# A change to a kernel

A Trainium2 kernel in raw Bass. Each change is traced through the code before it is run; then its result is given, and at the end why.

## The inputs

From the reference program:

~~~python
kernel_name = 'mk_lm_tower_d1_tok_ids256_r4_841f17'
~~~

The reference program's inputs, by name, type and shape:

~~~text
x: int32 [32, 128]
itok_BS_0_255: int32 [32, 128]
itok_BS_0_511: int32 [32, 128]
itok_BS_0_127: int32 [32, 128]
itok_BS_0_63: int32 [32, 128]
itok_BS_0_3: int32 [32, 128]
L0_tok_E_et: float32 [64, 16]
L0_tok_E_fc: float32 [64, 16]
L0_tok_E_sc: float32 [128, 16]
L0_tok_E_of: float32 [128, 16]
L0_tok_E_tt: float32 [64, 16]
L0_tok_E_rc: float32 [4, 16]
L0_tok_W: float32 [64, 96]
L0_tok_b: float32 [64]
L0_tok_gamma: float32 [64]
L0_tok_beta: float32 [64]
L0_attn_Q: float32 [8, 64, 64]
L0_attn_E: float32 [8, 64, 64]
L0_ffn_gamma: float32 [64]
L0_ffn_beta: float32 [64]
L0_ffn_Wr: float32 [64, 8]
L0_ffn_br: float32 [8]
L0_ffn_W1: float32 [8, 64, 128]
L0_ffn_b1: float32 [8, 128]
L0_ffn_W2: float32 [8, 128, 64]
L0_ffn_b2: float32 [8, 64]
~~~

## The kernel

This version passes the check below. Parts that the changes do not touch are left out, as marked.

~~~python
from contextlib import ExitStack
import concourse.bass as bass
from concourse import mybir
P = 128
ALU = mybir.AluOpType
ACT = mybir.ActivationFunctionType
AX = mybir.AxisListType
F32 = mybir.dt.float32
F16 = mybir.dt.float16
BF16 = mybir.dt.bfloat16
I32 = mybir.dt.int32
RMAX = bass.bass_isa.ReduceOp.max
class Steps:
    def __init__(self, eng, sem, base=0, per_iteration=None):
        self.eng, self.sem, self.base, self.n, self.per = eng, sem, base, 0, per_iteration
    def done(self, instruction):
        instruction.then_inc(self.sem, 1)
        self.n += 1
    def settle(self):
        self.eng.wait_ge(self.sem, self.base + self.n)
    def close(self):
        assert self.per is None or self.n == self.per, (self.n, self.per)
def lm_tower(nc, idx, tables, W, b, gamma, beta, Q, E, fgamma, fbeta, Wr, br, W1, b1, W2, b2, out):
    B, S = idx[0].shape
    N = B * S
    NT = N // P
    TG = 4
    NG = NT // TG
    GC = TG * P
    TR = 2 * TG
    D, KW = W.shape
    EMB = KW // len(tables)
    H = Q.shape[0]
    NX, _, FH = W1.shape
    HP = H // 2
    NC = 4
    EPS = 1e-5
    LIFT = (16.0, 1024.0, 1024.0)
# ... lines 39 to 41 left out
    with ExitStack() as ctx:
        def sb(name, shape, dt=F32):
            return ctx.enter_context(nc.sbuf_tensor(name, shape, dt))
        def sem(name):
            return ctx.enter_context(nc.semaphore(name))
        bank = [ctx.enter_context(nc.psum_tensor(f"bank{i}", [P, 512], F32)) for i in range(8)]
        ident = sb("ident", [P, P])
        ident16 = sb("ident16", [P, P], F16)
        fold = sb("fold", [P, D])
# ... lines 51 to 59 left out
        hid = sb("hid", [P, NX, GC])
# ... lines 61 to 91 left out
        down = sb("down", [P, 3])
# ... lines 93 to 95 left out
        w1_hi = sb("w1_hi", [P, NX, FH], F16)
        w1_lo = sb("w1_lo", [P, NX, FH], F16)
        wr_hi = sb("wr_hi", [P, NX], F16)
        wr_lo = sb("wr_lo", [P, NX], F16)
        b1_f = sb("b1_f", [FH, NX])
# ... lines 101 to 118 left out
        xT = sb("xT", [P, N], F16)
# ... lines 120 to 131 left out
        rT = sb("rT", [P, GC])
# ... lines 133 to 143 left out
        both = sb("both", [P, TR, NX])
# ... lines 145 to 180 left out
        back_ready = sem("back_ready"); h2_stats = sem("h2_stats")
# ... lines 182 to 186 left out
        hid_done = sem("hid_done"); hid_ready = sem("hid_ready"); w_done = sem("w_done")
        hw_ready = sem("hw_ready"); y_part = sem("y_part"); y_done = sem("y_done")
        yT_ready = sem("yT_ready"); fin_done = sem("fin_done"); res_ready = sem("res_ready")
        block = ctx.enter_context(nc.Block())
        N_WGT = 16 * 13
        ROUTE = 19
        OM_BANK = [0, 1, 2, 0, 1, 2, 0, 1]
        def q_bank(g, n):
            return bank[3 + n] if isinstance(g, int) and g == 0 else bank[4]
        def tiles(g):
            return bass.ds(g * TG, TG)
        def wait(eng, s, value):
            if not isinstance(value, int) or value > 0:
                eng.wait_ge(s, value)
        @block.sync
        def _(sp):
# ... lines 203 to 226 left out
            with sp.Fori(0, NG) as g:
                sp.wait_ge(res_ready, g + 1)
                sp.dma_start(out_v[:, bass.ds(g, 1), :, :].rearrange("p g t d -> p (g t) d"),
                             res_v[:, bass.ds(g, 1), :, :].rearrange("p g t d -> p (g t) d")).then_inc(s_out, 16)
            sp.wait_ge(s_out, 16 * NG)
        @block.gpsimd
        def _(pool):
            st = Steps(pool, pool_step)
            def link(ins):
                st.done(ins)
                st.settle()
            def select(a, pattern, base, slope, compare=ALU.not_equal, fill=1.0):
                link(pool.affine_select(out=a, in_=a, compare_op=compare, fill=fill, base=base, pattern=pattern,
                                        channel_multiplier=slope))
# ... lines 241 to 266 left out
            def over(a, g):
                return a[:, g * TG:(g + 1) * TG].unsqueeze(2).broadcast_to([P, TG, D])
            def embed_norm(g):
# ... lines 270 to 279 left out
                pool.tensor_tensor(h[:, g * TG:(g + 1) * TG, :], hn[:, :, :], bet[:, :].unsqueeze(1).broadcast_to([P, TG, D]),
                                   ALU.add).then_inc(h_ready, 1)
            def h_variance(g):
                lc = Steps(pool, pool_ln, (g - 2) * LN2, LN2)
                def f(k):
                    return hstats[:, g * TG:(g + 1) * TG, k]
# ... lines 286 to 301 left out
                lc.close()
                pool.tensor_tensor(var[:, g * TG:(g + 1) * TG], var[:, g * TG:(g + 1) * TG], diff[:, :], ALU.add).then_inc(var_ready, 1)
            def normal(g):
                pool.wait_ge(rstd_ready, g - 1)
                wait(pool, s_ready, g)
                wait(pool, s32_ready, g - 2)
                pool.tensor_tensor(sn[:, :, :], h[:, g * TG:(g + 1) * TG, :], over(mean, g), ALU.subtract).then_inc(sn_step, 1)
                pool.wait_ge(sn_step, g - 1)
                pool.tensor_tensor(sn[:, :, :], sn[:, :, :], over(rstd, g), ALU.mult).then_inc(sn_ready, 1)
            def keep(g, u):
                pool.wait_ge(sn_ready, g - 1)
                pool.wait_ge(a_done, (g - 1) * TG)
                pool.tensor_copy(s32[:, u, :, :], sn[:, :, :]).then_inc(s32_ready, 1)
# ... lines 315 to 340 left out
                def f(k):
                    return stats[:, x:y, k]
                def step(ins):
                    lc.done(ins)
                    lc.settle()
# ... lines 346 to 370 left out
        def _(dve):
            st = Steps(dve, dve_setup)
            def link(ins):
                st.done(ins)
                st.settle()
            def row(a):
                return a.rearrange("p a d -> p (a d)")
# ... lines 378 to 380 left out
            dve.wait_ge(s_w, 16)
            dve.tensor_reduce(w_abs[:, :], w_raw[:, :], AX.X, ALU.add, apply_absolute_value=True).then_inc(w_sum, 1)
            dve.wait_ge(s_idx, 96)
            dve.wait_ge(idx_zero, 1)
# ... lines 385 to 392 left out
            link(dve.scalar_tensor_tensor(out=w_pos[:, :], in0=w_pos[:, :], scalar=w_s[0:D, 0:1], in1=w_raw[:, :],
                                          op0=ALU.mult, op1=ALU.subtract))
            dve.tensor_tensor(w_pos[:, :], w_pos[:, :], w_raw[:, :], ALU.add).then_inc(w_ready, 1)
            dve.wait_ge(pe_embT, 5)
            dve.tensor_copy(wT[0:KW, :], bank[5][0:KW, 0:D]).then_inc(embT_ready, 1)
# ... lines 398 to 408 left out
            def one_hot(g, u):
                for c in range(NC):
                    if c == 0:
                        dve.wait_ge(spread, g * NC + 1)
                        src = bank[0][:, :]
                    else:
                        dve.wait_ge(copied, g * 3 + c)
                        src = idx_c[:, u, c, :]
                    dve.tensor_scalar(hot[:, u, c, :], src, row_id[:, c:c + 1], None, ALU.is_equal).then_inc(hot_ready, 1)
            def z_moments(g):
                dve.wait_ge(z_ready, g + 1)
                for t in range(TG):
                    tt = bass.ds(g * TG + t, 1)
                    dve.bn_stats(row(stats[:, tt, :]), row(z[:, tt, :])).then_inc(z_stats, 1)
            def scales(x, y):
                link(dve.tensor_scalar(peak_all[:, x:y], peak_all[:, x:y], 1e-30, None, ALU.max))
                link(dve.tensor_scalar(pow2[:, x:y].bitcast(I32), peak_all[:, x:y].bitcast(I32), 0x7F800000, None,
                                       ALU.bitwise_and))
                link(dve.reciprocal(up[:, x:y], pow2[:, x:y]))
                for k in range(x, y):
                    dve.tensor_scalar(up[:, k:k + 1], up[:, k:k + 1], LIFT[k], None, ALU.mult).then_inc(scale_ready, 1)
                    st.done(dve.tensor_scalar(down[:, k:k + 1], pow2[:, k:k + 1], 1.0 / LIFT[k], None, ALU.mult))
                st.settle()
            one_hot(0, 0)
            one_hot(1, 1)
            dve.wait_ge(s_wgt, N_WGT)
            dve.tensor_reduce(peak[:, 0:1], q_raw[:, :, :], AX.XY, ALU.max, apply_absolute_value=True).then_inc(s_peak, 1)
            link(dve.tensor_copy(beta_row[:, :], fb[0:D, 0:1].broadcast_to([D, P])))
            dve.wait_ge(s_amax, 1)
# ... lines 438 to 451 left out
                def f(k):
                    return stats[:, a:b, k]
# ... lines 454 to 464 left out
            def over(a, x, y):
                return a[:, x:y].unsqueeze(2).broadcast_to([P, y - x, D])
            def add_eps(x, y):
                dve.tensor_scalar(tmp[:, x:y], var[:, x:y], EPS, None, ALU.add).then_inc(batch_var, 1)
            def embed_scalars(x, y, root, n):
                dve.wait_ge(batch_sd, root)
                dve.reciprocal(rstd1[:, x:y], tmp2[:, x:y]).then_inc(ln1_ready, 1)
                dve.wait_ge(ln1_ready, n)
            def h_moments(g):
                wait(dve, h_ready, g)
                for t in range(TG):
                    tt = bass.ds(g * TG + t, 1)
                    dve.bn_stats(row(hstats[:, tt, :]), row(h[:, tt, :])).then_inc(h_stats, 1)
            def first_moments(g):
                x, y = g * TG, (g + 1) * TG
                h_moments(g)
                dve.wait_ge(h_stats, y)
                moments(hstats, mean, x, y)
                add_eps(x, y)
# ... lines 484 to 496 left out
            NA = (NG - 4) * TG
# ... lines 498 to 513 left out
            ch.settle()
            ch.done(dve.tensor_tensor(h0, z0, bet[:, :].unsqueeze(1).broadcast_to([P, TG, D]), ALU.add))
            ch.settle()
            first_moments(0)
            z_moments(NG - 3)
            first_normal(0, 2)
            dve.wait_ge(pe_bias, 1)
            link(dve.tensor_copy(b1_f[:, :], bank[7][:, 0:NX]))
            st.done(dve.tensor_tensor(b1_f[:, :], b1_f[:, :], bank[7][:, NX:2 * NX], ALU.add))
            st.done(dve.tensor_copy(br_f[:, :], bank[7][:, 2 * NX:3 * NX]))
            dve.tensor_copy(eT[:, :, :], bank[7][:, 256:256 + HP * D].rearrange("p (a d) -> p a d", d=D)).then_inc(e_ready, 1)
            first_moments(1)
            SX = 3
            def mask(g, t):
                wait(dve, a_done, (g - 1) * TG + t + 1)
                dve.wait_ge(om_done, g * TG + t + 1)
                for n in (2 * t, 2 * t + 1):
                    dve.tensor_tensor(om8[:, n, :, :], bank[5 + OM_BANK[n]][:, :].rearrange("p (h t) -> p h t", t=P),
                                      causal_q[:, :].unsqueeze(1).broadcast_to([P, HP, P]), ALU.mult).then_inc(om_ready, 1)
            def back(g):
                dve.wait_ge(back_done, g + 1)
                dve.tensor_tensor(h[:, tiles(g), :], h[:, tiles(g), :],
                                  bank[1][:, 256:512].rearrange("p (t d) -> p t d", d=D), ALU.add).then_inc(back_ready, 1)
            def sum_stats(g):
                dve.wait_ge(back_ready, g + 1)
                for t in range(TG):
                    tt = bass.ds(g * TG + t, 1)
                    dve.bn_stats(row(stats[:, tt, :]), row(h[:, tt, :])).then_inc(h2_stats, 1)
            def deviation(g):
                dve.wait_ge(sd_ready, g - 1)
                dve.reciprocal(rstd[:, tiles(g)], sd[:, tiles(g)]).then_inc(rstd_ready, 1)
            def s_lower(g):
                dve.wait_ge(s_hi_ready, g - 1)
                dve.tensor_tensor(s16[:, :, 2:4, :], sn[:, :, :].unsqueeze(2).broadcast_to([P, TG, 2, D]),
                                  s16[:, :, 0:2, :], ALU.subtract).then_inc(s_ready, 1)
            def q_lower(g, u, n):
                dve.wait_ge(qh_ready, g * HP + n + 1)
                dve.tensor_tensor(ql[:, u, n, :], q_bank(g, n)[:, :], qh[:, u, n, :], ALU.subtract).then_inc(q_used, 1)
            def expert_input(g, u):
                lc = Steps(dve, dve_ln3, g * SX, SX)
                wait(dve, xt_done, g - 1)
                wait(dve, x_ready, g - 1)
                lc.done(dve.tensor_tensor(x32[:, u, :, :], h[:, tiles(g), :],
                                          mean3[:, tiles(g)].unsqueeze(2).broadcast_to([P, TG, D]), ALU.subtract))
                lc.settle()
                lc.done(dve.tensor_tensor(x32[:, u, :, :], x32[:, u, :, :],
                                          rstd3[:, tiles(g)].unsqueeze(2).broadcast_to([P, TG, D]), ALU.mult))
                lc.settle()
                lc.done(dve.tensor_copy(x16[:, u, :, 0, :], x32[:, u, :, :]))
                lc.settle()
                lc.close()
                dve.tensor_tensor(x16[:, u, :, 1, :], x32[:, u, :, :], x16[:, u, :, 0, :],
                                  ALU.subtract).then_inc(x_ready, 1)
            def route(p, k, src):
                if k > 0:
                    dve.wait_ge(dve_gate, p * ROUTE + k)
                def wide(a):
                    return a[:, :].unsqueeze(2).broadcast_to([P, TR, NX])
                rank_w = rank[:, :].unsqueeze(1).broadcast_to([P, TR, NX])
                gates = gate16[:, bass.ds(p * TR, TR), :, :, :]
                thrice = both[:, :, :].unsqueeze(2).broadcast_to([P, TR, 3, NX])
                if k == 0:
                    dve.wait_ge(lg_done, (p + 1) * 2)
                    wait(dve, dve_gate, p * ROUTE)
                    ins = dve.scalar_tensor_tensor(out=lg[:, :, :],
                                                   in0=src[:, 256:256 + TR * NX].rearrange("p (t e) -> p t e", e=NX),
                                                   scalar=down[:, 2:3],
                                                   in1=br_f[:, :].unsqueeze(1).broadcast_to([P, TR, NX]),
                                                   op0=ALU.mult, op1=ALU.add)
                elif k == 1:
                    ins = dve.tensor_reduce(top1[:, :], lg[:, :, :], AX.X, ALU.max)
                elif k == 2:
                    ins = dve.tensor_tensor(pick[:, :, :], lg[:, :, :], wide(top1), ALU.is_equal)
                elif k in (3, 10):
                    ins = dve.tensor_tensor(pick[:, :, :], pick[:, :, :], rank_w, ALU.mult)
                elif k in (4, 11):
                    ins = dve.tensor_reduce(best[:, :], pick[:, :, :], AX.X, ALU.max)
                elif k == 5:
                    ins = dve.tensor_tensor(sel1[:, :, :], pick[:, :, :], wide(best), ALU.is_equal)
                elif k == 6:
                    ins = dve.scalar_tensor_tensor(out=lg2[:, :, :], in0=sel1[:, :, :], scalar=-3e38, in1=lg[:, :, :],
                                                   op0=ALU.mult, op1=ALU.add)
                elif k == 7:
                    ins = dve.tensor_reduce(top2[:, :], lg2[:, :, :], AX.X, ALU.max)
                elif k == 8:
                    ins = dve.tensor_tensor(gap[:, :], top2[:, :], top1[:, :], ALU.subtract)
                elif k == 9:
                    ins = dve.tensor_tensor(pick[:, :, :], lg2[:, :, :], wide(top2), ALU.is_equal)
                elif k == 12:
                    ins = dve.tensor_tensor(sel2[:, :, :], pick[:, :, :], wide(best), ALU.is_equal)
                elif k == 13:
                    ins = dve.tensor_tensor(both[:, :, :], sel1[:, :, :], sel2[:, :, :], ALU.add)
                elif k == 14:
                    ins = dve.tensor_tensor(diff2[:, :, :], sel2[:, :, :], sel1[:, :, :], ALU.subtract)
                elif k == 15:
                    dve.wait_ge(tanh_ready, p + 1)
                    ins = dve.scalar_tensor_tensor(out=diff2[:, :, :], in0=diff2[:, :, :], scalar=0.5, in1=wide(tanh),
                                                   op0=ALU.mult, op1=ALU.mult)
                elif k == 16:
                    ins = dve.scalar_tensor_tensor(out=both[:, :, :], in0=both[:, :, :], scalar=0.5,
                                                   in1=diff2[:, :, :], op0=ALU.mult, op1=ALU.add)
                elif k == 17:
                    ins = dve.tensor_copy(gates[:, :, :, 0, :], thrice)
                elif k == 18:
                    ins = dve.tensor_tensor(gates[:, :, :, 1, :], thrice, gates[:, :, :, 0, :], ALU.subtract)
                ins.then_inc(dve_gate, 1)
            def attend(g, u, first=False):
                left = NG - 1 - g if isinstance(g, int) else NG
                mask(g, 0)
                if left == 0:
                    dve.wait_ge(w1_hi_ready, 2)
                    dve.scalar_tensor_tensor(out=w1_lo[:, :, :], in0=w1_raw[:, :, :], scalar=up[:, 1:2],
                                             in1=w1_hi[:, :, :], op0=ALU.mult, op1=ALU.subtract).then_inc(w1_ready, 1)
                    dve.scalar_tensor_tensor(out=wr_lo[:, :], in0=wr_raw[:, :], scalar=up[:, 2:3],
                                             in1=wr_hi[:, :], op0=ALU.mult, op1=ALU.subtract).then_inc(w1_ready, 1)
                if left >= 1:
                    q_lower(g + 1, 1 - u, 0)
                if left >= 2:
                    deviation(g + 2)
                mask(g, 1)
                if left >= 1:
                    q_lower(g + 1, 1 - u, 1)
                if left == 1:
                    dve.wait_ge(s_amax, 2)
                    scales(1, 3)
                if left == 0:
                    dve.wait_ge(ln3_ready, 1)
                    expert_input(0, 0)
                mask(g, 2)
                if not first:
                    back(g - 1)
                if left == 0:
                    expert_input(1, 1)
                if left >= 2:
                    s_lower(g + 2)
                if left >= 1:
                    q_lower(g + 1, 1 - u, 2)
                if left >= 3:
                    h_moments(g + 3)
                mask(g, 3)
                if left >= 1:
                    q_lower(g + 1, 1 - u, 3)
                if left and not first:
                    sum_stats(g - 1)
            for n in range(HP):
                q_lower(0, 0, n)
            first_normal(1, 3)
            h_moments(2)
            attend(0, 0, first=True)
            z_moments(NG - 2)
            z_moments(NG - 1)
# ... lines 665 to 668 left out
            with dve.Fori(0, (NG - 4) // 2) as i:
                for u in (1, 0):
                    attend(i * 2 + (1 if u else 2), u)
            attend(NG - 3, 1)
            dve.wait_ge(w1_scaled, 2)
            dve.tensor_reduce(peak[:, 1:2], w1_raw[:, :, :], AX.XY, ALU.max, apply_absolute_value=True).then_inc(s_peak, 1)
            dve.tensor_reduce(peak[:, 2:3], wr_raw[:, :], AX.X, ALU.max, apply_absolute_value=True).then_inc(s_peak, 1)
            dve.wait_ge(s_b2, 96)
            link(dve.tensor_copy(b2_h[:, :], b2_raw[:, :]))
            link(dve.tensor_tensor(b2_raw[:, :], b2_raw[:, :], b2_h[:, :], ALU.subtract))
            link(dve.tensor_copy(b2_m[:, :], b2_raw[:, :]))
            link(dve.tensor_tensor(b2_raw[:, :], b2_raw[:, :], b2_m[:, :], ALU.subtract))
            dve.tensor_copy(b2_p[0:32, :], b2_h[0:32, :]).then_inc(b2_ready, 1)
            dve.tensor_copy(b2_p[32:64, :], b2_m[32:64, :]).then_inc(b2_ready, 1)
            dve.tensor_copy(b2_p[64:96, :], b2_raw[64:96, :]).then_inc(b2_ready, 1)
            link(dve.tensor_copy(rank[:, :], rank_i[:, :]))
            attend(NG - 2, 0)
            attend(NG - 1, 1)
            sum_stats(NG - 2)
            for k in range(ROUTE):
                route(0, k, bank[4])
            back(NG - 1)
            sum_stats(NG - 1)
            def finish(g):
                dve.wait_ge(fin_done, g + 1)
                dve.tensor_tensor(res[:, tiles(g), :], h[:, tiles(g), :],
                                  bank[7][:, 0:256].rearrange("p (t d) -> p t d", d=D), ALU.add).then_inc(res_ready, 1)
            def gated(g, e, first=False):
                dve.wait_ge(hid_ready, g * NX + e + 1)
                dve.wait_ge(w_done, g * NX + e + 1)
                if not first:
                    dve.wait_ge(y_part, (g - 1) * NX + e + 1)
                dve.tensor_tensor(hw[:, e, :], hid[:, e, :], bank[3 + e % 2][:, :], ALU.mult).then_inc(hw_ready, 1)
                if e == 4 and not first:
                    finish(g - 1)
            SLOTS = {6: (0, 3), 7: (3, 5), 8: (5, 7), 9: (7, 10), 10: (10, 12), 11: (12, 15), 12: (15, 17), 13: (17, 19)}
            def experts(p, first=False, more=True):
                for n in range(2 * NX):
                    gated(p * 2 + n // NX, n % NX, first and n < NX)
                    if more and n < 2:
                        expert_input(p * 2 + 2 + n, n)
                    if more and n in SLOTS:
                        for k in range(*SLOTS[n]):
                            route(p + 1, k, bank[2])
            experts(0, first=True)
            dve.wait_ge(ln3_ready, 2)
            with dve.Fori(1, NG // 2 - 1) as p:
                experts(p)
            experts(NG // 2 - 1, more=False)
            finish(NG - 1)
        @block.scalar
        def _(act):
# ... lines 721 to 727 left out
            for c in range(NC):
                act.wait_ge(pe_embT, c + 1)
                act.activation(embT[:, c, :], bank[1 + c][0:KW + 1, 0:P], ACT.Copy).then_inc(embT_ready, 1)
            def copies(g, u, first=False):
                for c in range(1, NC):
                    if not first:
                        act.wait_ge(hot_ready, (g - 2) * NC + c + 1)
                    act.wait_ge(spread, g * NC + c + 1)
                    act.activation(idx_c[:, u, c, :], bank[c][:, :], ACT.Copy).then_inc(copied, 1)
            def z_copy(g, u):
                act.wait_ge(z_done, g + 1)
                act.activation(z[:, tiles(g), :], bank[4 + u][:, 0:TG * D].rearrange("p (t d) -> p t d", d=D),
                               ACT.Copy).then_inc(z_ready, 1)
            copies(0, 0, True)
            copies(1, 1, True)
            act.wait_ge(scale_ready, 1)
            act.activation(q_hi[:, :], q_raw[:, :, :].rearrange("p h j -> p (h j)"), ACT.Copy,
                           scale=up[:, 0:1]).then_inc(q_hi_ready, 1)
            with act.Fori(1, NG // 2 - 1) as i:
                for u in range(2):
                    copies(i * 2 + u, u)
                    z_copy(i * 2 + u - 2, u)
            def root(n, x, y):
                act.wait_ge(batch_var, n)
                act.activation(tmp2[:, x:y], tmp[:, x:y], ACT.Sqrt).then_inc(batch_sd, 1)
            NA = (NG - 4) * TG
# ... lines 754 to 761 left out
            def deviation(g):
                act.wait_ge(var_ready, g - 1)
                act.activation(sd[:, tiles(g)], var[:, tiles(g)], ACT.Sqrt).then_inc(sd_ready, 1)
            def sT_copy(g, u):
                act.wait_ge(t_done, g + 1)
                wait(act, q_done, (g - 1) * HP)
                act.activation(sTm[:, u, :], bank[0][:, 0:256].bitcast(F16), ACT.Copy).then_inc(sTm_ready, 1)
                wait(act, om_done, (g - 1) * TG)
                act.activation(sTh[:, u, :], bank[0][:, 256:512].bitcast(F16), ACT.Copy).then_inc(sT_ready, 1)
                act.activation(sTl[:, u, :], bank[1][:, 0:256].bitcast(F16), ACT.Copy).then_inc(sT_ready, 1)
            def s_upper(g):
                act.wait_ge(sn_ready, g - 1)
                act.wait_ge(t_done, g)
                act.activation(s16[:, :, 0:2, :], sn[:, :, :].unsqueeze(2).broadcast_to([P, TG, 2, D]),
                               ACT.Copy).then_inc(s_hi_ready, 1)
            def q_upper(g, u, n):
                act.wait_ge(q_done, g * HP + n + 1)
                wait(act, om_done, (g - 1) * TG)
                act.activation(qh[:, u, n, :], q_bank(g, n)[:, :], ACT.Copy).then_inc(qh_ready, 1)
            def a_copy(g, t):
                act.wait_ge(a_done, g * TG + t + 1)
                wait(act, r_done, g)
                act.activation(aT[:, :, t * P:(t + 1) * P], bank[3][:, :].rearrange("p (a t) -> p a t", t=P),
                               ACT.Copy).then_inc(a_ready, 1)
            def r_copy(g):
                act.wait_ge(r_done, g + 1)
                wait(act, back_done, g)
                act.activation(rT[:, :], bank[2][:, :], ACT.Copy).then_inc(rT_ready, 1)
            def attend(g, u, first=False):
                left = NG - 1 - g if isinstance(g, int) else NG
                if left >= 1:
                    q_upper(g + 1, 1 - u, 0)
                if left >= 2:
                    deviation(g + 2)
                if not first:
                    r_copy(g - 1)
                if left >= 1:
                    q_upper(g + 1, 1 - u, 1)
                a_copy(g, 0)
                if left >= 2:
                    s_upper(g + 2)
                if left >= 1:
                    q_upper(g + 1, 1 - u, 2)
                a_copy(g, 1)
                if left >= 1:
                    q_upper(g + 1, 1 - u, 3)
                if left == 0:
                    xT_copy(0, bank[4])
                a_copy(g, 2)
                if left == 0:
                    xT_copy(1, bank[4])
                if left >= 2:
                    sT_copy(g + 2, u)
                a_copy(g, 3)
# ... lines 816 to 819 left out
            sT_copy(1, 1)
            attend(0, 0, first=True)
            root(4, NA, NT)
            act.wait_ge(pe_bias, 1)
            act.activation(w1_raw[:, :, :], w1_raw[:, :, :], ACT.Copy, scale=fg[:, 0:1]).then_inc(w1_scaled, 1)
            act.activation(wr_raw[:, :], wr_raw[:, :], ACT.Copy, scale=fg[:, 0:1]).then_inc(w1_scaled, 1)
            with act.Fori(0, (NG - 4) // 2) as i:
                for u in (1, 0):
                    attend(i * 2 + (1 if u else 2), u)
            attend(NG - 3, 1)
            attend(NG - 2, 0)
            act.wait_ge(batch_sd, 4)
            act.activation(tmp2[:, 0:1], ones[:, 0:1], ACT.Gelu)
            act.wait_ge(scale_ready, 3)
            act.activation(wr_hi[:, :], wr_raw[:, :], ACT.Copy, scale=up[:, 2:3]).then_inc(w1_hi_ready, 1)
            act.activation(w1_hi[:, :, :], w1_raw[:, :, :], ACT.Copy, scale=up[:, 1:2]).then_inc(w1_hi_ready, 1)
            def xT_copy(g, src):
                act.wait_ge(xt_done, g + 1)
                act.activation(xT[:, bass.ds(g * GC, GC)], src[:, 0:256].bitcast(F16), ACT.Copy).then_inc(xT_ready, 1)
            def tanh_gap(p):
                act.wait_ge(dve_gate, p * ROUTE + 9)
                act.activation(tanh[:, :], gap[:, :], ACT.Tanh, scale=0.5).then_inc(tanh_ready, 1)
            attend(NG - 1, 1)
            r_copy(NG - 1)
            tanh_gap(0)
            def gT_copy(g, u):
                act.wait_ge(gt_done, g + 1)
                wait(act, w_done, (g - 1) * NX)
                act.activation(gT[:, u, :], bank[7][0:96, 256:512].bitcast(F16), ACT.Copy).then_inc(gT_ready, 1)
            def yT_copy(g, u):
                act.wait_ge(y_part, (g + 1) * NX)
                wait(act, fin_done, g)
                act.activation(yT[:, :], bank[5 + u][:, :], ACT.Copy).then_inc(yT_ready, 1)
            def gelus(g, u, p, first, more):
                for e in range(NX):
                    if more and not first and u == 0 and e in (3, 5):
                        xT_copy(g + 2 + (e == 5), bank[2])
                    if more and u == 1 and e == 4:
                        tanh_gap(p + 1)
                    act.wait_ge(hid_done, g * NX + e + 1)
                    if not first:
                        act.wait_ge(hw_ready, (g - 1) * NX + e + 1)
                    act.activation(hid[:, e, :], bank[e % 2][:, :], ACT.Gelu, bias=b1_f[:, e:e + 1],
                                   scale=down[:, 1:2]).then_inc(hid_ready, 1)
                    if e == 1 and not first:
                        yT_copy(g - 1, 1 - u)
                    if (u == 0 and not first and e == 6) or (more and u == 1 and e == 7):
                        gT_copy(g + 1, 1 - u)
                if first:
                    gT_copy(0, 0)
                    xT_copy(2, bank[2])
                    xT_copy(3, bank[2])
                    gT_copy(1, 1)
            def experts(p, first=False, more=True):
                for u in range(2):
                    gelus(p * 2 + u, u, p, first and u == 0, more)
            experts(0, first=True)
            with act.Fori(1, NG // 2 - 1) as p:
                experts(p)
            experts(NG // 2 - 1, more=False)
            yT_copy(NG - 1, 1)
        @block.tensor
        def _(pe):
            pe.wait_ge(w_sum, 1)
            pe.wait_ge(s_ones, 1)
            pe.matmul(bank[0][:, 0:1], ones[0:D, :], w_abs[:, :], start=True, stop=True).then_inc(pe_wabs, 1)
            pe.wait_ge(s_id, 1)
            pe.wait_ge(s_emb, 16 * 7)
            pe.wait_ge(one_ready, 1)
            for c in range(NC):
                pe.transpose(bank[1 + c][0:KW + 1, 0:P], emb[:, c, :], ident[:, :]).then_inc(pe_embT, 1)
            pe.wait_ge(w_ready, 1)
            pe.transpose(bank[5][0:KW, 0:D], w_pos[:, :], ident[0:D, 0:D]).then_inc(pe_embT, 1)
            pe.wait_ge(embT_ready, 5)
            for c in range(NC):
                mm = pe.matmul(bank[6][:, c * D:(c + 1) * D], embT[:, c, :], wT[:, :], start=True, stop=True)
            mm.then_inc(pe_tab, 1)
            def spread_idx(g, first=False):
                for c in range(NC):
                    if not first:
                        if c == 0:
                            pe.wait_ge(hot_ready, (g - 1) * NC + 1)
                        else:
                            pe.wait_ge(copied, (g - 1) * 3 + c)
                    pe.matmul(bank[c][:, :], sel[:, c * P:(c + 1) * P],
                              idx_b[:, g * GC:(g + 1) * GC] if isinstance(g, int) else idx_b[:, bass.ds(g * GC, GC)],
                              start=True, stop=True).then_inc(spread, 1)
            def look_up(g, u):
                pe.wait_ge(hot_ready, (g + 1) * NC)
                wait(pe, z_ready, g - 1)
                for t in range(TG):
                    for c in range(NC):
                        for k in range(3):
                            mm = pe.matmul(bank[4 + u][:, t * D:(t + 1) * D], hot[:, u, c, t * P:(t + 1) * P],
                                           tab[:, c, k, :], start=(c == 0 and k == 0), stop=(c == NC - 1 and k == 2))
                mm.then_inc(z_done, 1)
            pe.wait_ge(idx_ready, 2)
            pe.wait_ge(s_sel, 1)
            spread_idx(0, True)
            spread_idx(1)
            pe.wait_ge(tab_ready, 1)
# ... lines 921 to 933 left out
            pe.matmul(bank[7][:, 2 * NX:3 * NX], beta_row[:, :], wr_raw[0:D, :], start=True, stop=False)
            pe.matmul(bank[7][:, 2 * NX:3 * NX], ones[0:1, :], br_raw[:, :], start=False, stop=True)
            for n in range(HP):
                mm = pe.transpose(bank[7][:, 256 + n * D:256 + (n + 1) * D],
                                  e_raw[:, 2 * n:2 * n + 2, :].rearrange("p h d -> p (h d)"), ident[0:D, 0:D])
            mm.then_inc(pe_bias, 1)
            look_up(NG - 2, 0)
            look_up(NG - 1, 1)
            def turn(g):
                pe.wait_ge(s_ready, g + 1)
                wait(pe, back_ready, g - 2)
                wait(pe, sT_ready, 2 * g)
                for dst, k in ((bank[0][:, 0:256], 1), (bank[0][:, 256:512], 0), (bank[1][:, 0:256], 2)):
                    for t in range(TG):
                        mm = pe.transpose(dst[:, t * 64:(t + 1) * 64].bitcast(F16),
                                          s16[:, t, k:k + 2, :].rearrange("p k d -> p (k d)"), ident16[:, :])
                mm.then_inc(t_done, 1)
            def project(g, u, n):
                pe.wait_ge(sTm_ready, g + 1)
                wait(pe, q_used, g * HP + n if not isinstance(g, int) or g > 0 else 0)
                for k, w in enumerate((q_hi, q_lo)):
                    mm = pe.matmul(q_bank(g, n)[:, :], w[:, n * P:(n + 1) * P], sTm[:, u, :],
                                   start=(k == 0), stop=(k == 1))
                mm.then_inc(q_done, 1)
            def omega(g, u, t):
                wait(pe, om_ready, g * 2 * TG + [0, 1, 3, 5][t])
                if t == 0:
                    pe.wait_ge(sT_ready, 2 * (g + 1))
                    pe.wait_ge(q_used, (g + 1) * HP)
                tt = slice(t * P, (t + 1) * P)
                for k, (sx, qx) in enumerate(((sTh, qh), (sTh, ql), (sTl, qh))):
                    for par in range(2):
                        r = slice(par * D, par * D + D)
                        mm = pe.matmul(bank[5 + OM_BANK[2 * t + par]][:, :], sx[r, u, tt], qx[r, u, :, tt],
                                       start=(k == 0), stop=(k == 2))
                mm.then_inc(om_done, 1)
            def weigh(g, u, t):
                if t == 0:
                    wait(pe, s32_ready, g - 1)
                wait(pe, a_ready, g * TG + t)
                pe.wait_ge(om_ready, (g * TG + t + 1) * 2)
                for par in range(2):
                    mm = pe.matmul(bank[3][par * D:par * D + D, :], s32[:, u, t, :],
                                   om8[:, 2 * t + par, :, :].rearrange("p a t -> p (a t)"), start=True, stop=True)
                mm.then_inc(a_done, 1)
            def mix(g):
                pe.wait_ge(a_ready, (g + 1) * TG)
                wait(pe, rT_ready, g)
                for n in range(HP):
                    o = n % 2 * D
                    mm = pe.matmul(bank[2][o:o + D, :], eT[:, n, :], aT[:, n, :], start=(n < 2), stop=(n >= 2))
                mm.then_inc(r_done, 1)
            def back(g):
                pe.wait_ge(rT_ready, g + 1)
                for t in range(TG):
                    mm = pe.matmul(bank[1][:, 256 + t * D:256 + (t + 1) * D], rT[:, t * P:(t + 1) * P], fold[:, :],
                                   start=True, stop=True)
                mm.then_inc(back_done, 1)
            def turn_x(g, u, dst):
                pe.wait_ge(x_ready, g + 1)
                wait(pe, xT_ready, g)
                for t in range(TG):
                    mm = pe.transpose(dst[:, t * 64:(t + 1) * 64].bitcast(F16),
                                      x16[:, u, t, :, :].rearrange("p k d -> p (k d)"), ident16[:, :])
                mm.then_inc(xt_done, 1)
            def logits(g, u, p, dst):
                pe.wait_ge(xT_ready, g + 1)
                wait(pe, dve_gate, p * ROUTE - (ROUTE - 1))
                for t in range(TG):
                    o = dst[:, 256 + (u * TG + t) * NX:256 + (u * TG + t + 1) * NX]
                    x = xT[:, bass.ds(g * GC + t * P, P)]
                    pe.matmul(o, x, wr_hi[:, :], start=True, stop=False)
                    mm = pe.matmul(o, x, wr_lo[:, :], start=False, stop=True)
                mm.then_inc(lg_done, 1)
            def attend(g, u, first=False):
                left = NG - 1 - g if isinstance(g, int) else NG
                omega(g, u, 0)
                if first:
                    turn(1)
                if left >= 1:
                    project(g + 1, 1 - u, 0)
                if not first:
                    mix(g - 1)
                omega(g, u, 1)
                if left >= 1:
                    project(g + 1, 1 - u, 1)
                weigh(g, u, 0)
                if not first:
                    back(g - 1)
                omega(g, u, 2)
                if left >= 1:
                    project(g + 1, 1 - u, 2)
                weigh(g, u, 1)
                if left == 0:
                    turn_x(0, 0, bank[4])
                omega(g, u, 3)
                if left >= 1:
                    project(g + 1, 1 - u, 3)
                if left == 0:
                    pe.wait_ge(w1_ready, 2)
                    logits(0, 0, 0, bank[4])
                weigh(g, u, 2)
                if left >= 2:
                    turn(g + 2)
                if left == 0:
                    turn_x(1, 1, bank[4])
                weigh(g, u, 3)
                if left == 0:
                    logits(1, 1, 0, bank[4])
            turn(0)
            pe.wait_ge(z_ready, NG)
            for n in range(HP):
                project(0, 0, n)
            pe.wait_ge(e_ready, 1)
            attend(0, 0, first=True)
            with pe.Fori(0, (NG - 4) // 2) as i:
                for u in (1, 0):
                    attend(i * 2 + (1 if u else 2), u)
            for g in range(NG - 3, NG):
                attend(g, g % 2)
            mix(NG - 1)
            back(NG - 1)
            pe.wait_ge(back_ready, NG)
            def hidden(g, e):
                wait(pe, hid_ready, g * NX + e - 1)
                rhs = xT[:, g * GC:(g + 1) * GC] if isinstance(g, int) else xT[:, bass.ds(g * GC, GC)]
                for k, w in enumerate((w1_hi, w1_lo)):
                    mm = pe.matmul(bank[e % 2][:, :], w[:, e, :], rhs, start=(k == 0), stop=(k == 1))
                mm.then_inc(hid_done, 1)
            def turn_gate(g, p):
                pe.wait_ge(dve_gate, (p + 1) * ROUTE)
                wait(pe, res_ready, g - 1)
                for t in range(TG):
                    src = gate16[:, bass.ds(g * TG + t, 1), :, :, :].rearrange("p a x y e -> p (a x y e)")
                    mm = pe.transpose(bank[7][0:96, 256 + t * 64:256 + (t + 1) * 64].bitcast(F16), src, ident16[:, :])
                mm.then_inc(gt_done, 1)
            def spread_gate(g, u, e):
                if e == 0:
                    pe.wait_ge(gT_ready, g + 1)
                wait(pe, hw_ready, g * NX + e - 1)
                pe.matmul(bank[3 + e % 2][:, :], sel_w[:, e, :], gT[:, u, :], start=True, stop=True).then_inc(w_done, 1)
            def outer(g, u, e):
                pe.wait_ge(hw_ready, g * NX + e + 1)
                o = e % 2 * D
                if e == 0:
                    wait(pe, yT_ready, g - 1)
                    pe.matmul(bank[5 + u][0:D, :], b2_p[:, :], gT[:, u, :], start=True, stop=False)
                mm = pe.matmul(bank[5 + u][o:o + D, :], w2[:, e, :], hw[:, e, :], start=(e == 1), stop=(e >= NX - 2))
                mm.then_inc(y_part, 1)
            def finish(g):
                pe.wait_ge(yT_ready, g + 1)
                for t in range(TG):
                    mm = pe.matmul(bank[7][:, t * D:(t + 1) * D], yT[:, t * P:(t + 1) * P], fold[:, :],
                                   start=True, stop=True)
                mm.then_inc(fin_done, 1)
            def experts(p, first=False, more=True):
                if first:
                    for e in range(NX):
                        hidden(0, e)
                    turn_gate(0, 0)
                for n in range(2 * NX):
                    u, e = n // NX, n % NX
                    g = p * 2 + u
                    start = first and u == 0
                    if not start:
                        hidden(g, e)
                    spread_gate(g, u, e)
                    if e >= 2:
                        outer(g, u, e - 2)
                    elif not start:
                        outer(g - 1, 1 - u, NX - 2 + e)
                    if more and n in (2, 4):
                        turn_x(g + n // 2 + 1, n // 2 - 1, bank[2])
                    if more and n in (3, 5):
                        logits(g + n // 2 + 1, n // 2 - 1, p + 1, bank[2])
                    if e == 4 and not start:
                        finish(g - 1)
                    if n == 6:
                        turn_gate(g + 1, p)
                    if more and n == 15:
                        turn_gate(g + 1, p + 1)
            pe.wait_ge(b2_ready, 3)
            pe.wait_ge(gate_zero, 1)
            experts(0, first=True)
            with pe.Fori(1, NG // 2 - 1) as p:
                experts(p)
            experts(NG // 2 - 1, more=False)
            outer(NG - 1, 1, NX - 2)
            outer(NG - 1, 1, NX - 1)
            finish(NG - 1)
_INS = ['x', 'itok_BS_0_255', 'itok_BS_0_511', 'itok_BS_0_127', 'itok_BS_0_63', 'itok_BS_0_3',
# ... lines 1125 to 1127 left out
def kernel(**inputs):
# ... lines 1129 to 1131 left out
    from concourse.bass_utils import run_bass_kernel_spmd as _run
    nc = _bacc.Bacc("TRN2", target_bir_lowering=False, num_devices=1)
    arrays, args = {}, []
    for name in _INS:
        a = _np.ascontiguousarray(inputs[name])
        arrays[f"in_{name}_dram"] = a
        args.append(nc.dram_tensor(f"in_{name}_dram", a.shape, _mybir.dt.from_np(a.dtype), kind="ExternalInput").ap())
    B, S = inputs['x'].shape
    D = inputs['L0_tok_W'].shape[0]
    out = nc.dram_tensor("out_dram", (B, S, D), _mybir.dt.float32, kind="ExternalOutput").ap()
# ... lines 1142 to 1145 left out
~~~

## The check

Each version is built for the chip and then run in the instruction-level simulator with its race detector on. The run must end, and the outputs must be finite and agree with the reference within bounds. A version can fail by a data race, a semaphore race, a deadlock, NaN or inf, wrong values, a read of memory that it has not written, or a refusal by the build. The simulator fills memory that was never written with NaN and refuses most reads of bytes that still belong to an earlier tile.

## Change 1, to the kernel above

~~~diff
--- before.py
+++ after.py
@@ -530,10 +530,10 @@
                 for n in (2 * t, 2 * t + 1):
                     dve.tensor_tensor(om8[:, n, :, :], bank[5 + OM_BANK[n]][:, :].rearrange("p (h t) -> p h t", t=P),
                                       causal_q[:, :].unsqueeze(1).broadcast_to([P, HP, P]), ALU.mult).then_inc(om_ready, 1)
-            def back(g):
+            def back(g, src):
                 dve.wait_ge(back_done, g + 1)
                 dve.tensor_tensor(h[:, tiles(g), :], h[:, tiles(g), :],
-                                  bank[1][:, 256:512].rearrange("p (t d) -> p t d", d=D), ALU.add).then_inc(back_ready, 1)
+                                  src.rearrange("p (t d) -> p t d", d=D), ALU.add).then_inc(back_ready, 1)
             def sum_stats(g):
                 dve.wait_ge(back_ready, g + 1)
                 for t in range(TG):
@@ -641,7 +641,7 @@
                     expert_input(0, 0)
                 mask(g, 2)
                 if not first:
-                    back(g - 1)
+                    back(g - 1, bank[1][:, 256:512])
                 if left == 0:
                     expert_input(1, 1)
                 if left >= 2:
@@ -687,7 +687,7 @@
             sum_stats(NG - 2)
             for k in range(ROUTE):
                 route(0, k, bank[4])
-            back(NG - 1)
+            back(NG - 1, bank[6][:, 0:256])
             sum_stats(NG - 1)
             def finish(g):
                 dve.wait_ge(fin_done, g + 1)
@@ -840,8 +840,12 @@
                 act.wait_ge(dve_gate, p * ROUTE + 9)
                 act.activation(tanh[:, :], gap[:, :], ACT.Tanh, scale=0.5).then_inc(tanh_ready, 1)
             attend(NG - 1, 1)
-            r_copy(NG - 1)
-            tanh_gap(0)
+            def gelu(g, e, first=False):
+                act.wait_ge(hid_done, g * NX + e + 1)
+                if not first:
+                    act.wait_ge(hw_ready, (g - 1) * NX + e + 1)
+                act.activation(hid[:, e, :], bank[e % 2][:, :], ACT.Gelu, bias=b1_f[:, e:e + 1],
+                               scale=down[:, 1:2]).then_inc(hid_ready, 1)
             def gT_copy(g, u):
                 act.wait_ge(gt_done, g + 1)
                 wait(act, w_done, (g - 1) * NX)
@@ -850,29 +854,27 @@
                 act.wait_ge(y_part, (g + 1) * NX)
                 wait(act, fin_done, g)
                 act.activation(yT[:, :], bank[5 + u][:, :], ACT.Copy).then_inc(yT_ready, 1)
-            def gelus(g, u, p, first, more):
-                for e in range(NX):
-                    if more and not first and u == 0 and e in (3, 5):
-                        xT_copy(g + 2 + (e == 5), bank[2])
-                    if more and u == 1 and e == 4:
+            def experts(p, first=False, more=True):
+                for n in range(2 * NX):
+                    u, e = n // NX, n % NX
+                    g = p * 2 + u
+                    start = first and u == 0
+                    if start and e == 0:
+                        gelu(0, 0, True)
+                        r_copy(NG - 1)
+                        tanh_gap(0)
+                        continue
+                    if more and n in ((5, 7) if start else (3, 5)):
+                        xT_copy(g + 2 + (n == (7 if start else 5)), bank[2])
+                    if more and n == NX + 4:
                         tanh_gap(p + 1)
-                    act.wait_ge(hid_done, g * NX + e + 1)
-                    if not first:
-                        act.wait_ge(hw_ready, (g - 1) * NX + e + 1)
-                    act.activation(hid[:, e, :], bank[e % 2][:, :], ACT.Gelu, bias=b1_f[:, e:e + 1],
-                                   scale=down[:, 1:2]).then_inc(hid_ready, 1)
-                    if e == 1 and not first:
+                    gelu(g, e, start)
+                    if start and e == 2:
+                        gT_copy(0, 0)
+                    if e == 1 and not start:
                         yT_copy(g - 1, 1 - u)
-                    if (u == 0 and not first and e == 6) or (more and u == 1 and e == 7):
+                    if n == (7 if start else 6) or (more and n == 2 * NX - 1):
                         gT_copy(g + 1, 1 - u)
-                if first:
-                    gT_copy(0, 0)
-                    xT_copy(2, bank[2])
-                    xT_copy(3, bank[2])
-                    gT_copy(1, 1)
-            def experts(p, first=False, more=True):
-                for u in range(2):
-                    gelus(p * 2 + u, u, p, first and u == 0, more)
             experts(0, first=True)
             with act.Fori(1, NG // 2 - 1) as p:
                 experts(p)
@@ -983,10 +985,10 @@
                     o = n % 2 * D
                     mm = pe.matmul(bank[2][o:o + D, :], eT[:, n, :], aT[:, n, :], start=(n < 2), stop=(n >= 2))
                 mm.then_inc(r_done, 1)
-            def back(g):
+            def back(g, dst):
                 pe.wait_ge(rT_ready, g + 1)
                 for t in range(TG):
-                    mm = pe.matmul(bank[1][:, 256 + t * D:256 + (t + 1) * D], rT[:, t * P:(t + 1) * P], fold[:, :],
+                    mm = pe.matmul(dst[:, t * D:(t + 1) * D], rT[:, t * P:(t + 1) * P], fold[:, :],
                                    start=True, stop=True)
                 mm.then_inc(back_done, 1)
             def turn_x(g, u, dst):
@@ -1005,6 +1007,12 @@
                     pe.matmul(o, x, wr_hi[:, :], start=True, stop=False)
                     mm = pe.matmul(o, x, wr_lo[:, :], start=False, stop=True)
                 mm.then_inc(lg_done, 1)
+            def hidden(g, e):
+                wait(pe, hid_ready, g * NX + e - 1)
+                rhs = xT[:, g * GC:(g + 1) * GC] if isinstance(g, int) else xT[:, bass.ds(g * GC, GC)]
+                for k, w in enumerate((w1_hi, w1_lo)):
+                    mm = pe.matmul(bank[e % 2][:, :], w[:, e, :], rhs, start=(k == 0), stop=(k == 1))
+                mm.then_inc(hid_done, 1)
             def attend(g, u, first=False):
                 left = NG - 1 - g if isinstance(g, int) else NG
                 omega(g, u, 0)
@@ -1019,7 +1027,7 @@
                     project(g + 1, 1 - u, 1)
                 weigh(g, u, 0)
                 if not first:
-                    back(g - 1)
+                    back(g - 1, bank[1][:, 256:512])
                 omega(g, u, 2)
                 if left >= 1:
                     project(g + 1, 1 - u, 2)
@@ -1040,6 +1048,7 @@
                 weigh(g, u, 3)
                 if left == 0:
                     logits(1, 1, 0, bank[4])
+                    hidden(0, 0)
             turn(0)
             pe.wait_ge(z_ready, NG)
             for n in range(HP):
@@ -1052,14 +1061,9 @@
             for g in range(NG - 3, NG):
                 attend(g, g % 2)
             mix(NG - 1)
-            back(NG - 1)
-            pe.wait_ge(back_ready, NG)
-            def hidden(g, e):
-                wait(pe, hid_ready, g * NX + e - 1)
-                rhs = xT[:, g * GC:(g + 1) * GC] if isinstance(g, int) else xT[:, bass.ds(g * GC, GC)]
-                for k, w in enumerate((w1_hi, w1_lo)):
-                    mm = pe.matmul(bank[e % 2][:, :], w[:, e, :], rhs, start=(k == 0), stop=(k == 1))
-                mm.then_inc(hid_done, 1)
+            pe.wait_ge(back_ready, NG - 1)
+            hidden(0, 1)
+            back(NG - 1, bank[6][:, 0:256])
             def turn_gate(g, p):
                 pe.wait_ge(dve_gate, (p + 1) * ROUTE)
                 wait(pe, res_ready, g - 1)
@@ -1088,15 +1092,17 @@
                 mm.then_inc(fin_done, 1)
             def experts(p, first=False, more=True):
                 if first:
-                    for e in range(NX):
-                        hidden(0, e)
+                    hidden(0, 2)
                     turn_gate(0, 0)
+                    hidden(0, 3)
                 for n in range(2 * NX):
                     u, e = n // NX, n % NX
                     g = p * 2 + u
                     start = first and u == 0
                     if not start:
                         hidden(g, e)
+                    elif 2 <= e < NX - 2:
+                        hidden(g, e + 2)
                     spread_gate(g, u, e)
                     if e >= 2:
                         outer(g, u, e - 2)
~~~

### Trace

1. Hunks in order.
- DVE `back(g, src)`: the PSUM source becomes an argument. In attend it is still `bank[1][:, 256:512]`; the final call reads `bank[6][:, 0:256]`.
- ACT: the tail `r_copy(NG - 1)`, `tanh_gap(0)` moves behind `gelu(0, 0, True)`. `gelus` becomes a flat `experts` loop over n, with new places for `gT_copy` and `xT_copy` in the first trip (hid, bank[0], bank[1], bank[2], bank[7]).
- PE `back(g, dst)`: the same destination switch.
- PE `hidden` moves up. `hidden(0, 0)` is issued at the end of attend(NG-1).
- PE tail: `wait_ge(back_ready, NG)` becomes NG-1, then `hidden(0, 1)`, then `back` into bank[6].
- PE first trip: `hidden(0, 2)`, turn_gate, `hidden(0, 3)`, then hidden e+2 at e = 2..5.
Partly left out: first_normal, moments, embed_norm, h_variance, twice_normal, kernel; none is changed.

2. `hidden(0, 0)` writes bank[0] with no wait (`hid_ready` value is -1). Could ACT still be reading bank[0]? Its last readers are the sTm and sTh copies of group NG-1. `project(NG-1, ..)` waits `sTm_ready` NG and `omega(NG-1, u, 0)` waits `sT_ready` 2*NG, both earlier on PE. Operands: logits(0) waited `xT_ready` 1 for xT[:, 0:GC], and `w1_ready` 2 covers w1_lo directly. It covers w1_hi too, since DVE waits `w1_hi_ready` 2 first. All bytes are written and ordered.

3. `hidden(0, 1)` overwrites all of bank[1]. Columns 0:256 were read by the sTl copy, covered by `sT_ready` 2*NG. Columns 256:512 are read by DVE `back(NG-2)`, which makes `back_ready` NG-1, since groups 0..NG-2 each add one. The new wait is exactly that. Can DVE reach it? In attend(NG-1) it follows mask(.,2) and `expert_input(0, 0)`, which need only om_done, a_done and ln3_ready, all produced before this PE point. The lowered count is therefore enough and is reachable.

4. `back(NG-1, bank[6][:, 0:256])`: who else touches bank[6]? OM_BANK value 1 appears at n = 1, 4, 7, so omega writes it and mask reads it. `weigh(NG-1, u, 3)` waits `om_ready` (g*TG+4)*2 = 2*NG*TG, every mask of every group. So no DVE read remains when PE writes bank[6]. Each of the four matmuls has start=True and one column range of D = 64. A later start clears bits only, as the Trainium skill says on PSUM, and nothing accumulates there, so the data stays.

5. Next user of bank[6]: `outer(1, 1, 0)`, bank[5 + 1], at n = 10. It waits `hw_ready` 9. DVE issues gated only after `sum_stats(NG-1)`, whose wait is `back_ready` NG, the completion of the bank[6] read. That wait orders the reader before any hw_ready increment. The DVE operand is legal: one PSUM tensor, the other, h, in SBUF.

6. The dropped `back_ready` NG wait: what else leaned on it? Bank[2], for turn_x(2): `back(NG-1)` itself waits `rT_ready` NG, so r_copy has read it. Bank[3], for spread_gate: mix(NG-1) waits `a_ready` NG*TG. Bank[4], for spread_gate e = 1: its own hw_ready value is 0, but `turn_gate(0, 0)` earlier waits `dve_gate` 19, past the route 0 read, and logits(1) waited `xT_ready` 2. Bank[5] and bank[7]: the masks, as in step 4. Each has another closer.

7. Does the start cycle? ACT `gelu(0, 0)` needs hid_done 1, from inside attend(NG-1). r_copy(NG-1) needs r_done NG, and mix is issued before hidden(0, 1). Then rT_ready NG releases PE back. tanh_gap(0) needs dve_gate 9: route 0..8 follow `lg_done` 2, already issued. tanh_ready 1 releases route 15, and DVE then reaches back(NG-1) with back_done NG. No edge points backward. rT is overwritten only after back_done NG-1.

8. Gelu constants: can `b1_f` and `down` be unsettled now that gelu(0,0) is earlier? b1_f's `st.done` is settled by later `link` calls, and `down[:, 1:2]` by `st.settle()` in scales(1, 3) at attend(NG-2). DVE then issues the w1_lo operations, and PE waits w1_ready before hidden. The chain reaches ACT through hid_done.

9. First trip by hand (NX = 8, from 2*NX-1 = 15). PE hidden(0,2) waits hid_ready 1. turn_gate(0,0) waits dve_gate 19. hidden(0,3) waits hid_ready 2, from gelu(0,1) after tanh_gap. ACT runs gelu 1, gelu 2 (hid_done 3), gT_copy(0,0) (gt_done 1). PE n = 0, 1 spread into bank[3], bank[4]. n = 2: hidden(0,4) waits hid_ready 3; spread waits hw_ready 1; turn_x(2) waits x_ready 3, from DVE n = 0. n = 3: hidden(0,5) waits hid_ready 4; logits(2) waits xT_ready 3.

10. ACT gives xT_copy(2) at n = 5, after gelu(0,4), which needs hid_done 5: hidden(0,4) was PE n = 2, issued. PE n = 4: hidden(0,6) waits hid_ready 5, and turn_x(3) waits xT_ready 3 before overwriting bank[2]. n = 5: hidden(0,7) waits hid_ready 6 (gelu 5, hid_done 6 from n = 3). logits(3) waits xT_ready 4. ACT's xT_copy(3) comes at n = 7 after gelu(0,6), hid_done 7 from PE n = 4. No circular wait. DVE route(1, 0) at slot 6 waits lg_done 4, from PE n = 5, which itself needs only hw_ready 4.

11. n = 6: turn_gate(1,0) rewrites bank[7] after `gT_ready` 1 was waited at spread e = 0. ACT gT_copy(1,1) follows gelu(0,7) at n = 7. PE n = 8: hidden(1,0) waits hid_ready 7, the last reader of bank[0]; spread(1,1,0) waits gT_ready 2. yT_copy(0, 0) at n = 9 waits y_part 8, from outer(0,0,7) at PE n = 9, whose hidden(1,1) waits only hid_ready 8. finish(0) into bank[7] follows gT_ready 2, so gT_copy cannot overlap it. turn_gate(2) waits res_ready 1.

12. Middle and last trips. For start False, xT copies are at n = 3, 5 with g+2 and g+3; tanh at n = 12; yT at e = 1; gT at n = 6, and at n = 15 when more: the replaced conditions, term for term. In the first trip's second half n is 8 or above, so 3, 5, 6 cannot match. In the last trip gT_copy at n = 6 stays and the one at 15 drops. `hidden` runs 8 times for group 0: 0, 1, 2, 3, then 4..7; hid_done 8 agrees.

13. Weighing: no fault found. The riskiest new access is PE `back` into bank[6], closed by weigh's `om_ready` wait before it and by `sum_stats(NG - 1)` waiting `back_ready` NG after it. Next is hidden(0, 1) over bank[1], closed by `wait_ge(back_ready, NG - 1)`. The forecast is that it ends with correct values.

Verdict before the run: it passes the check (chance of passing: 91 in 100).

### Result

The version passed the check.

## Why change 1 passed

A near version failed with a data race:

~~~text
PsumBankConflict: PSUM bank conflict (core 0): PE WRITE(bank7) and the earlier DVE READ(bank7) both use PSUM bank 7, partitions 0-31, and nothing orders them: the earlier instruction is DVE instruction #363 and engine PE is only synchronized with DVE instructions through #362.
Prior Instruction I-1443 : DVE TensorTensor wait:S[back_done]>=8 out=[dt.float32@h_set+1792:[[2048, 128], [1, 256]]] in=[dt.float32@h_set+1792:[[2048, 128], [1, 256]], dt.float32@bank7_set:[[512, 128], [1, 256]]] op=AluOpType.add  update:S[back_ready]++1
[cut]
~~~

From that version to this one:

~~~diff
--- before.py
+++ after.py
@@ -688,5 +688,5 @@
             for k in range(ROUTE):
                 route(0, k, bank[4])
-            back(NG - 1, bank[7][:, 0:256])
+            back(NG - 1, bank[6][:, 0:256])
             sum_stats(NG - 1)
             def finish(g):
@@ -1064,5 +1064,5 @@
             pe.wait_ge(back_ready, NG - 1)
             hidden(0, 1)
-            back(NG - 1, bank[7][:, 0:256])
+            back(NG - 1, bank[6][:, 0:256])
             def turn_gate(g, p):
                 pe.wait_ge(dve_gate, (p + 1) * ROUTE)
~~~

The tightest place is the last `back`, now that `pe.wait_ge(back_ready, NG)` is only `NG - 1`. PE runs on without knowing that DVE has read the result.

In the near version the result lay in bank 7. DVE #363 (I-1443, an add that waits `back_done` 8, so NG is 8) read it. The message says PE was synchronized only through DVE #362. The PE writer is cut off; likely it is `turn_gate(0, 0)`, whose only effective wait is `dve_gate` 19. That semaphore is raised by the last `route` step, which DVE issues just before `back(NG - 1, ...)`. The transposes go to columns from 256 and the read covers 0:256, but the bank and partitions 0-31 are shared. The deciding rule is in the message and the Trainium skill's PSUM page alike: two engines conflict per bank and quadrant, whatever the columns.

Bank 6 has no such early writer. Before `back`, weigh's `om_ready` wait covers every mask read. After it, the first PE write is `outer(1, 1, 0)`, behind `pe.wait_ge(hw_ready, g * NX + e + 1)`, value 9. DVE makes no `hw_ready` increment before `sum_stats(NG - 1)` has waited `back_ready` NG. In the earlier kernel the removed NG wait gave this order directly.

On a chip. No chip run of this version is shown, and a pass in the simulator leaves that open.

The trace in hindsight. The forecast was right. Steps 4 and 5 decided it: bank 6 is free before `back`, and its next writer comes after the DVE read. Step 6 asked what else leaned on the dropped wait and found another closer for each bank. Step 10 is false in "which itself needs only hw_ready 4": PE n = 5 also waits `hid_ready` 6 in `hidden(0, 7)`, and its logits wait `xT_ready` 4 and `dve_gate` 1. None of these closes a cycle. The pass settles, in the simulator, the start order of step 7 and the bank 7 reuse of step 11. Step 3 names `ln3_ready` as already produced, but the lines that raise it are left out; the unchanged `turn_x(0, 0, bank[4])` bears it out, since PE waits there for `x_ready` 1, which DVE raises only after its `ln3_ready` wait.

To carry over. When a wait on a read's completion is lowered and the result moves to another PSUM bank, find the next writer of that whole bank on the other engine, whatever its columns, and check that its wait is raised after that very read, not by the instruction before it.
